# A change to a kernel

A Trainium2 kernel in raw Bass. Each change is traced through the code before it is run; then its result is given, and at the end why.

## The inputs

From the reference program:

~~~python
kernel_name = 'mk_seq_preln_d2_jaxref_r8_461a20'
~~~

The reference program's inputs, by name, type and shape:

~~~text
L0_attn_resid_pre: float32 [2, 1024, 256]
L0_attn_Wq: float32 [2048, 256]
L0_attn_Wk: float32 [2048, 256]
L0_attn_Wv: float32 [2048, 256]
L0_attn_Wo: float32 [256, 2048]
L0_ffn_w_gate_up: float32 [2048, 256]
L0_ffn_w_proj: float32 [256, 1024]
L1_attn_in_proj_weight: float32 [1024, 256]
L1_attn_conv1d_weight: float32 [512, 4]
L1_attn_x_proj_weight: float32 [160, 512]
L1_attn_dt_proj_weight: float32 [512, 128]
L1_attn_dt_proj_bias: float32 [512]
L1_attn_A_log: float32 [512, 16]
L1_attn_D: float32 [512]
L1_attn_out_proj_weight: float32 [256, 512]
L1_ffn_w_gate: float32 [256, 1024]
L1_ffn_w_up: float32 [256, 1024]
L1_ffn_w_down: float32 [1024, 256]
~~~

## The kernel

This version passes the check below. Parts that the changes do not touch are left out, as marked.

~~~python
import math
from contextlib import ExitStack
import numpy as np
import concourse.bass as bass
from concourse import mybir
F32 = mybir.dt.float32
F32R = mybir.dt.float32r
BF16 = mybir.dt.bfloat16
ACT = mybir.ActivationFunctionType
ALU = mybir.AluOpType
AX_X = mybir.AxisListType.X
P = 128
BANK = 512
B, S, D = 2, 1024, 256
KD = D // P
TILES = S // P
H, DH = 16, 128
PAIRS = H // 2
F = 4 * D
KF = F // P
GROUP = 64
DI, DN, DR, DC = 512, 16, 128, 4
DT = DI // P
CLIP = 1024.0
MASKED = -1.0e32
LN_EPS = 1e-5
RMS_EPS = float(np.finfo(np.float32).eps)
SCALE = 1.0 / math.sqrt(DH)
BIG = 3.0e38
def program(nc, x_in, slopes_in, wqk_in, wv_in, wo_in, wgu0_in, wp0_in, win_in, wx_in, wdt_in,
            wout_in, vec_in, alog_in, wgu1_in, wdn1_in, out):
    ctx = ExitStack()
    with ctx:
        def sem(name):
            return ctx.enter_context(nc.semaphore(name))
        def dram(name, shape, dt):
            return nc.dram_tensor(name, shape, dt).ap()
        def place(stack, name, shape, dt=F32):
            return stack.enter_context(nc.sbuf_tensor(name, shape, dt))
# ... lines 40 to 51 left out
        ps = ctx.enter_context(nc.psum_tensor("ps", [P, 8, BANK], F32))
# ... lines 53 to 56 left out
        NQ = KD * 2 * F + KF * D
        NG = NQ // GROUP
# ... lines 59 to 97 left out
        def causal_row(qt):
            return qt * (qt + 1) // 2 * P, (qt + 1) * P
# ... lines 100 to 112 left out
        f_ssq = place(mem, "f_ssq", [P, 2])
# ... lines 114 to 185 left out
        (fw_in, fw_hi, fw_lo, f_stat, f_mv, f_eps, f_rstd, f_xn_s, f_xt, f_xt_hi, f_xt_lo, f_gu, f_silu, f_hd,
         f_ss, f_ssp, f_inv_s, f_absd, f_step, f_sp, f_ht, f_ht_hi, f_ht_lo, f_dn, f_res, out_s) = (
            sem(n) for n in (
                "fw_in", "fw_hi", "fw_lo", "f_stat", "f_mv", "f_eps", "f_rstd", "f_xn", "f_xt_full", "f_xt_hi",
# ... lines 190 to 202 left out
        def phase_end(eng, me, number):
            eng.drain().then_inc(ends[me], 1)
            for other in ends:
                if other != me:
                    eng.wait_ge(ends[other], number)
        def passes(exact_weights=False):
            return ((0, 0), (1, 0)) if exact_weights else ((0, 0), (0, 1), (1, 0))
        def s_bank(n):
            return 2 * (n % 2)
        (PH_QUANT, PH_LN_A0, PH_A0, PH_O0, PH_LN_A1, PH_A1, PH_O1, PH_F0, PH_MW0, PH_M0, PH_MS0, PH_MP0,
         PH_MW1, PH_M1, PH_MS1, PH_MP1, PH_F1) = range(1, 18)
        LN_A, LN_M = (PH_LN_A0, PH_LN_A1), (PH_MW0, PH_MW1)
        @block.sync
        def _(sp):
# ... lines 217 to 230 left out
            for b in range(B):
# ... lines 232 to 234 left out
                def weights(q):
                    sp.dma_start(wqk_raw[:, :, :, :].rearrange("p k m c -> p (k m c)"),
                                 wqk_in[bass.ds(q, 1)].rearrange("o p n -> (o p) n")).then_inc(w_in, 16)
                    sp.dma_start(wv_raw[:, :, :].rearrange("p k c -> p (k c)"),
                                 wv_in[bass.ds(q, 1)].rearrange("o p n -> (o p) n")).then_inc(w_in, 16)
                def pair(q, load):
                    for u in range(2):
                        for g in range(2):
                            sp.wait_ge(z_read, (q + first) * 4 + (2 * u + g + 1 + 2))
                            sp.sem_inc(seen, 1)
                            sp.dma_start(z_dram[:, bass.ds((q * 2 + u) * S + g * BANK, BANK)],
                                         z_buf[:, g, :]).then_inc(z_st[g], 16)
                            if load and u == 0 and g == 0:
                                sp.wait_ge(w_lo_s, (q + first) * 2 + 4)
                                sp.sem_inc(seen, 1)
                                weights(q + 2)
                weights(0)
                sp.wait_ge(w_lo_s, first * 2 + 2)
                weights(1)
                with sp.Fori(0, PAIRS - 2) as q:
                    pair(q, True)
                pair(PAIRS - 2, False)
                pair(PAIRS - 1, False)
                sp.wait_ge(w_in, 32 * PAIRS * (b + 1))
                for g in range(2):
# ... lines 260 to 269 left out
            for b in range(B):
# ... lines 271 to 284 left out
                phase_end(sp, "sp", LN_M[b] + 1)
                with sp.Fori(0, DN // 2) as it:
                    for v in range(2):
                        sp.wait_ge(y_added, (it + (DN // 2) * b) * 6 + (3 * v + 3))
                        sp.sem_inc(seen, 1)
                        sp.wait_ge(hc_dve, (it + (DN // 2) * b) * 4 + (2 * v + 1))
                        sp.sem_inc(seen, 1)
                        sp.dma_start(m_B[:, v, :], bc_dram[bass.ds(it * 2 + (v + 2 * DN * b), 1), :]
                                     .broadcast_to([P, S])).then_inc(bc_in[v], 16)
# ... lines 294 to 300 left out
            sp.dma_start(f_raw2[:, :], wdn1_in).then_inc(fw_in, 16)
            with sp.Fori(0, B * TILES // 2) as it:
                sp.wait_ge(f_res, (it + B * TILES // 2) * 2 + 2 + 2)
                sp.sem_inc(seen, 1)
                sp.dma_start(out[bass.ds(it * 2 * P, 2 * P), :].rearrange("(t p) d -> p t d", p=P),
                             x[:, bass.ds(it * 2, 2), :]).then_inc(out_s, 16)
            sp.wait_ge(out_s, 16 * (B * TILES // 2))
        def pe_norm(pe, n, xn, LN=None):
            for half in range(2):
                for k in range(KD):
                    for t in range(4):
                        if k == 0:
                            pe.wait_ge(n_xn, TILES * n + 4 * half + t + 1)
                        mm = nc.tensor.transpose(ps[:, 2 * half + k, t * P:(t + 1) * P],
                                                 xn[:, 4 * half + t, k * P:(k + 1) * P], ident[:, :])
                    mm.then_inc(n_tp, 1)
        def base(p):
            return p * 20 + 8
        def use_of(k, last=False):
            if last:
                return k - 4
            return k - 4 + 2 * (k >= 8)
        QK_USE = (4, 5, 14, 15)
        NEXT_SCORES = 16
        def pe_qk(pe, p, m, count):
            pe.wait_ge(w_lo_s, p * 2 + 1)
            if count is not None:
                pe.wait_ge(s_read, count)
            u, kind = m // 2, m % 2
# ... lines 330 to 350 left out
        def score_cols(qt):
            n = (qt + 1) * P
            if n <= P:
                return 0, n, [(0, 2 * P)]
            if n <= BANK:
                return 0, n, [(0, n)]
            if n < BANK + 2 * P:
                return 2 * P, n, [(0, 2 * P), (2 * P, n)]
            return 0, n, [(0, BANK), (BANK, n)]
# ... lines 360 to 374 left out
        PT_FIRST = {(0, 0): 0, (0, 1): 4, (1, 0): 12, (1, 1): 16}
        def pe_values(pe, p, u, g, between):
            def row(r):
                return causal_row(4 * g + r)[0]
# ... lines 379 to 408 left out
        def pe_attention(pe, b):
            first = PAIRS * b
            def body(p, last):
                B0 = base(p)
                def score(k):
                    use = use_of(k, last)
                    return lambda: pe_scores(pe, p, k, None if k < 6 else B0 + (use - 1))
                def next_score(k):
                    return lambda: pe_scores(pe, p + 1, k, B0 + (NEXT_SCORES + k - 1))
                pe_v(pe, p)
                pe_values(pe, p, 0, 0, {0: [score(4), score(5)], 1: [score(6)], 2: [score(7)]})
                if not last:
                    for m in (0, 1):
                        pe_qk(pe, p + 1, m, B0 + (QK_USE[m] - 1))
                pe_values(pe, p, 0, 1, {1: [score(8)], 2: [score(9)], 3: [score(10)], 4: [score(11)]})
                pe_values(pe, p, 1, 0, {0: [score(12), score(13)], 1: [score(14)], 2: [score(15)]})
                if not last:
                    for m in (2, 3):
                        pe_qk(pe, p + 1, m, B0 + (QK_USE[m] - 1))
                pe_values(pe, p, 1, 1, {} if last else {i + 1: [next_score(i)] for i in range(4)})
            for m in range(4):
                pe_qk(pe, first, m, None if m < 2 else 20 * first + m - 1)
            for k in range(4):
                pe_scores(pe, first, k, 20 * first + 4 + k - 1)
            with pe.Fori(0, PAIRS - 1) as it:
                body(it + first, False)
            body(first + PAIRS - 1, True)
        def pe_out(pe, b):
            pe.wait_ge(wo_in_s, 32 * (b + 1))
            for t in range(TILES):
                cols = ps[:, t, 0:D]
                for h in range(H):
                    mm = nc.tensor.matmul(cols, z_sb[:, h, t * P:(t + 1) * P], wo_sb[:, h, :],
                                          start=(h == 0), stop=(h == H - 1))
                mm.then_inc(o_full, 1)
        def pe_ffn(pe, kind, n_bodies):
            first = kind * n_bodies
            exact = kind == 0
            def xt(p):
                for j in range(2):
                    pe.wait_ge(f_xn_s, p * 2 + (j + 1))
                    for k in range(KD):
                        mm = nc.tensor.transpose(ps[:, 4, j * D + k * P:j * D + (k + 1) * P],
                                                 f_xn[:, j, k * P:(k + 1) * P], ident[:, :])
                    mm.then_inc(f_xt, 1)
            def gate_up(p, j):
                pe.wait_ge(f_xt_lo, p + 1)
                for c in range(2):
                    s = 2 * j + c
                    pe.wait_ge(f_hd, p * 4 + (s + 1))
                    for half in range(2):
                        seq = [(a, w, k) for a, w in passes(exact) for k in range(KD)]
                        for i, (a, w, k) in enumerate(seq):
                            mm = nc.tensor.matmul(ps[:, 2 * (s % 2) + half, :],
                                                  (f_xh, f_xl)[a][:, j, k * P:(k + 1) * P],
                                                  (gu_hi, gu_lo)[w][:, k, half * F + c * BANK:half * F + (c + 1) * BANK],
                                                  start=(i == 0), stop=(i == len(seq) - 1))
                    mm.then_inc(f_gu, 1)
            def down(p, j):
                for q in range(2):
                    pe.wait_ge(f_ht_lo, p * 4 + (2 * j + q + 1))
                    if exact:
                        pe.wait_ge(f_hd, p * 4 + (2 * j + q + 1 + 2))
                    else:
                        pe.wait_ge(f_sp, (p - first) * 2 + (j + 1))
                    for i in range(4):
                        blk = 4 * q + i
                        mm = nc.tensor.transpose(ps[:, 5 + q, i * P:(i + 1) * P],
                                                 f_h[:, j, blk * P:(blk + 1) * P], ident[:, :])
                    mm.then_inc(f_ht, 1)
                pe.wait_ge(f_ht_lo, p * 4 + (2 * j + 2 + 2))
                pe.wait_ge(f_res, p * 2 + (j + 2))
                seq = [(a, w, k) for a, w in passes(exact) for k in range(KF)]
                for i, (a, w, k) in enumerate(seq):
                    mm = nc.tensor.matmul(ps[:, 7, j * D:(j + 1) * D], (f_hh, f_hl)[a][:, j, k * P:(k + 1) * P],
                                          (dn_hi, dn_lo)[w][:, k, :], start=(i == 0), stop=(i == len(seq) - 1))
                mm.then_inc(f_dn, 1)
            def body(p, last):
                gate_up(p, 0)
                gate_up(p, 1)
                if not last:
                    xt(p + 1)
                down(p, 0)
                down(p, 1)
            pe.wait_ge(fw_in, 32 * (kind + 1))
            if kind:
                pe.wait_ge(fw_lo, 2)
            xt(first)
            with pe.Fori(0, n_bodies - 1) as it:
                body(it + first, False)
            body(first + n_bodies - 1, True)
        def pe_mamba_pre(pe, b):
            for e in range(2 * DT):
                for c in range(2):
                    n = 2 * e + c
                    if n >= 8:
                        pe.wait_ge(m_in_read, 16 * b + n - 7)
                    seq = [(a, w, k) for a, w in passes() for k in range(KD)]
                    for i, (a, w, k) in enumerate(seq):
                        mm = nc.tensor.matmul(ps[:, n % 8, :], (win_hi, win_lo)[w][:, k, e * P:(e + 1) * P],
                                              (m_xh, m_xl)[a][:, k, c * BANK:(c + 1) * BANK],
                                              start=(i == 0), stop=(i == len(seq) - 1))
                    mm.then_inc(m_in_full, 1)
            pe.wait_ge(m_in_read, 16 * (b + 1))
            for c in range(2):
                for part, (lo_c, hi_c) in enumerate(((0, DR), (DR, DR + 2 * DN))):
                    for k in range(DT):
                        if c == 0 and part == 0:
                            pe.wait_ge(m_xc_lo, DT * b + k + 1)
                        for a, w in passes():
                            first = k == 0 and (a, w) == (0, 0)
                            mm = nc.tensor.matmul(ps[0:hi_c - lo_c, 2 * c + part, :],
                                                  (wx_hi, wx_lo)[w][:, k, lo_c:hi_c],
                                                  (xc_hi, xc_lo)[a][:, k, c * BANK:(c + 1) * BANK],
                                                  start=first, stop=(k == DT - 1 and (a, w) == (1, 0)))
                    mm.then_inc(m_xd_full, 1)
            for e in range(DT):
                if e == 2:
                    pe.wait_ge(m_xd_lo, 2 * (b + 1))
                    pe.wait_ge(m_xd_read, 4 * (b + 1))
                for c in range(2):
                    if e == 0:
                        pe.wait_ge(m_xd_lo, 2 * b + c + 1)
                    for i, (a, w) in enumerate(passes()):
                        mm = nc.tensor.matmul(ps[:, (4 + 2 * e + c) % 8, :], (wdt_hi, wdt_lo)[w][:, e * P:(e + 1) * P],
                                              (m_dl_h, m_dl_l)[a][:, c * BANK:(c + 1) * BANK],
                                              start=(i == 0), stop=(i == 2))
                mm.then_inc(m_dt_full, 1)
        def pe_mamba_post(pe, b):
            pe.wait_ge(y_lo, DT * (b + 1))
            for t in range(TILES):
                cols = ps[:, t, 0:D]
                seq = [(a, w, k) for a, w in passes() for k in range(DT)]
                for i, (a, w, k) in enumerate(seq):
                    mm = nc.tensor.matmul(cols, (m_yh, m_yl)[a][:, k, t * P:(t + 1) * P],
                                          (wout_hi, wout_lo)[w][:, k, :], start=(i == 0), stop=(i == len(seq) - 1))
                mm.then_inc(m_o_full, 1)
# ... lines 546 to 581 left out
        def act_norm(act, n, hi):
            for half in range(2):
                for k in range(KD):
                    act.wait_ge(n_tp, 4 * n + 2 * half + k + 1)
                    nc.scalar.activation(hi[:, k, half * BANK:(half + 1) * BANK], ps[:, 2 * half + k, :],
                                         ACT.Copy).then_inc(n_hi, 1)
        def act_attention(act, b):
            first = PAIRS * b
            flat4, flat3 = "p a b c -> p (a b c)", "p a b -> p (a b)"
            def split_qk(p):
                act.wait_ge(w_in, p * 32 + 32)
                nc.scalar.activation(wqk_hi[:, :, :, :].rearrange(flat4), wqk_raw[:, :, :, :].rearrange(flat4),
                                     ACT.Copy).then_inc(w_hi_s, 1)
            def split_v(p):
                nc.scalar.activation(wv_hi[:, :, :].rearrange(flat3), wv_raw[:, :, :].rearrange(flat3),
                                     ACT.Copy).then_inc(w_hi_s, 1)
            def qk(p, m, use):
                act.wait_ge(s_full, use + 1)
                nc.scalar.activation(qk_hi[:, m, :], ps[:, s_bank(m):s_bank(m) + 2, :].rearrange("p a n -> p (a n)"),
                                     ACT.Copy, scale=SCALE if m % 2 == 0 else 1.0).then_inc(hi_done, 1)
            def v(p, m):
                act.wait_ge(v_full, p * 2 + (m + 1))
                act.wait_ge(pv_done, p * 24 + 3)
                nc.scalar.activation(v_sb[:, 4 * m:4 * m + 4, :].rearrange("p t n -> p (t n)"),
                                     ps[:, s_bank(m):s_bank(m) + 2, :].rearrange("p a n -> p (a n)"),
                                     ACT.Copy).then_inc(v_read, 1)
            def exps(p, k):
                at, n = causal_row(k % 8)
                act.wait_ge(masked, p * 16 + (k + 1))
                nc.scalar.activation(prob[:, at:at + n], prob[:, at:at + n], ACT.Exp, bias=nmax[:, k:k + 1],
                                     scale=-1.0, accum_out=rsum[:, k:k + 1]).then_inc(exp_done, 1)
            def pts(p, u, g, j):
                idx = PT_FIRST[u, g] + j
                act.wait_ge(pt_full, p * 24 + (idx + 1))
                act.wait_ge(pv_done, p * 24 + (idx + 1))
                r0 = max(0, j - 4 * g)
                nc.scalar.activation(pt[:, idx % 3, r0 * P:BANK], ps[:, 4 + idx % 2, r0 * P:BANK],
                                     ACT.Copy).then_inc(pt_read, 1)
            def z(p, u, g):
                act.wait_ge(pv_done, p * 24 + (PT_FIRST[u, g] + 4 * (g + 1) + 3))
                act.wait_ge(z_st[g], p * 32 + (16 * u + 16))
                nc.scalar.activation(z_buf[:, g, :], ps[:, 6 + g, :], ACT.Copy).then_inc(z_read, 1)
            def body(p, last):
                B0 = base(p)
                if not last:
                    split_qk(p + 1)
                v(p, 0)
                v(p, 1)
                for u in range(2):
                    pts(p, u, 0, 0)
                    exps(p, 8 * u + 4)
                    pts(p, u, 0, 1)
                    exps(p, 8 * u + 5)
                    pts(p, u, 0, 2)
                    pts(p, u, 0, 3)
                    z(p, u, 0)
                    exps(p, 8 * u + 6)
                    exps(p, 8 * u + 7)
                    if not last:
                        if u == 0:
                            split_v(p + 1)
                        for m in (2 * u, 2 * u + 1):
                            qk(p + 1, m, B0 + QK_USE[m])
                    for j in range(8):
                        pts(p, u, 1, j)
                        if 1 <= j <= 4 and not (last and u == 1):
                            exps(p if u == 0 else p + 1, 8 + j - 1 if u == 0 else j - 1)
                    z(p, u, 1)
            split_qk(first)
            split_v(first)
            for m in range(4):
                qk(first, m, 20 * first + m)
            for k in range(4):
                exps(first, k)
            with act.Fori(0, PAIRS - 1) as it:
                body(it + first, False)
            body(first + PAIRS - 1, True)
        def act_ffn(act, kind, n_bodies):
            first = kind * n_bodies
            def xt_hi(p):
                act.wait_ge(f_xt, p * 2 + 2)
                nc.scalar.activation(f_xh[:, :, :].rearrange("p j d -> p (j d)"), ps[:, 4, :],
                                     ACT.Copy).then_inc(f_xt_hi, 1)
            def silu(p, s):
                act.wait_ge(f_gu, p * 4 + (s + 1))
                nc.scalar.activation(f_sg[:, s % 2, :], ps[:, 2 * (s % 2), :], ACT.Silu).then_inc(f_silu, 1)
            def after(p, j):
                act.wait_ge(f_hd, p * 4 + (2 * j + 2 + 2))
                if kind == 0:
                    if j == 1:
                        act.wait_ge(f_ss, p * 2 + 1)
                    nc.scalar.activation(f_sq[:, j, :], f_h[:, j, :], ACT.Square,
                                         accum_out=f_ssq[:, j:j + 1]).then_inc(f_ss, 1)
                else:
                    nc.scalar.activation(f_abs[:, j, :], f_h[:, j, :], ACT.Abs).then_inc(f_absd, 1)
            def ht_hi(p, j):
                for q in range(2):
                    act.wait_ge(f_ht, p * 4 + (2 * j + q + 1))
                    nc.scalar.activation(f_hh[:, j, q * BANK:(q + 1) * BANK], ps[:, 5 + q, :],
                                         ACT.Copy).then_inc(f_ht_hi, 1)
            def body(p, last):
                for s in range(4):
                    silu(p, s)
                    if s == 1:
                        after(p, 0)
                after(p, 1)
                if not last:
                    xt_hi(p + 1)
                ht_hi(p, 0)
                ht_hi(p, 1)
            if kind:
                act.wait_ge(fw_in, 64)
                nc.scalar.activation(gu_hi[:, :, :].rearrange("p k n -> p (k n)"), f_raw[:, :], ACT.Copy).then_inc(fw_hi, 1)
                nc.scalar.activation(dn_hi[:, :, :].rearrange("p k n -> p (k n)"), f_raw2[:, :], ACT.Copy).then_inc(fw_hi, 1)
            xt_hi(first)
            with act.Fori(0, n_bodies - 1) as it:
                body(it + first, False)
            body(first + n_bodies - 1, True)
        def mamba_weights():
            flat3 = "p k n -> p (k n)"
            nx = DT * (DR + 2 * DN)
            return ((m_wraw[:, :], win_hi[:, :, :].rearrange(flat3), win_lo[:, :, :].rearrange(flat3)),
                    (m_wraw[:, 0:nx], wx_hi[:, :, :].rearrange(flat3), wx_lo[:, :, :].rearrange(flat3)),
                    (m_wraw[:, nx:nx + DI], wdt_hi[:, :], wdt_lo[:, :]),
                    (m_delta[:, 0, 0:DT * D], wout_hi[:, :, :].rearrange(flat3), wout_lo[:, :, :].rearrange(flat3)))
        def act_mamba_weights(act, b):
            for n, (raw, hi, _) in enumerate(mamba_weights()):
                act.wait_ge(mw_in, 64 * b + 16 if n == 0 else 64 * (b + 1))
                nc.scalar.activation(hi, raw, ACT.Copy).then_inc(mw_hi, 1)
        def act_mamba_pre(act, b):
            act.wait_ge(m_pad, b + 1)
            for e in range(2 * DT):
                for c in range(2):
                    act.wait_ge(m_in_full, 16 * b + 2 * e + c + 1)
                    bank = ps[:, (2 * e + c) % 8, :]
                    if e < DT:
                        if e >= 2:
                            act.wait_ge(m_conv, DT * b + e - 1)
                        nc.scalar.activation(m_xp[:, e % 2, DC - 1 + c * BANK:DC - 1 + (c + 1) * BANK], bank,
                                             ACT.Copy).then_inc(m_in_read, 1)
                    else:
                        nc.scalar.activation(m_z[:, e - DT, c * BANK:(c + 1) * BANK], bank,
                                             ACT.Silu).then_inc(m_in_read, 1)
            for e in range(DT):
                act.wait_ge(m_conv, DT * b + e + 1)
                nc.scalar.activation(m_xc[:, e, :], m_delta[:, e, :], ACT.Silu).then_inc(m_silu, 1)
                act.wait_ge(m_silu, DT * b + e + 1)
                nc.scalar.activation(xc_hi[:, e, :], m_xc[:, e, :], ACT.Copy).then_inc(m_xc_hi, 1)
# ... lines 730 to 749 left out
        def act_mamba_scan(act, b):
            with act.Fori(0, DN // 2) as it:
                for v in range(2):
                    for e in range(DT):
                        n = (it + (DN // 2) * b) * 8 + (4 * v + e)
                        act.wait_ge(scan_done, n + 1)
                        nc.scalar.activation(m_da[:, e % 2, :], m_delta[:, e, :], ACT.Exp,
                                             scale=negA[:, bass.ds(it * 8 + (4 * v + e), 1)]).then_inc(da_done, 1)
        def act_mamba_post(act, b):
            for e in range(DT):
                act.wait_ge(yz_done, DT * b + e + 1)
                nc.scalar.activation(m_yh[:, e, :], m_y[:, e, :], ACT.Copy).then_inc(y_hi, 1)
        @block.scalar
        def _(act):
# ... lines 764 to 767 left out
            nc.scalar.activation(negA[:, :], alog[:, :], ACT.Exp).then_inc(q_act, 1)
            act.sem_inc(pt_read, 2)
            act.sem_inc(z_read, 2)
            for n in range(12):
                act.wait_ge(q_tp, n + 1)
# ... lines 773 to 810 left out
        def dve_attention(dve, b):
            first = PAIRS * b
            def head_bias(p, u):
                if not isinstance(p, int) or p != first:
                    dve.wait_ge(masked, (p - 1) * 16 + (8 * u + 8))
                nc.vector.tensor_scalar(bias[:, u, :], ramp[:, :], slopes[:, bass.ds((p - first) * 2 + u, 1)],
                                        None, ALU.mult).then_inc(bias_ready, 1)
# ... lines 818 to 826 left out
            def scores(p, k, use):
# ... lines 828 to 834 left out
                dve.wait_ge(s_read, use + 1)
                dve.sem_inc(seen, 1)
                nc.vector.tensor_tensor_reduce(out=tile, in0=tile, in1=bias[:, k // 8, S - n:S], scale=-1.0,
                                               scalar=BIG, op0=ALU.add, op1=ALU.min,
                                               accum_out=nmax[:, k:k + 1]).then_inc(masked, 1)
            def recip(p, k):
                dve.wait_ge(exp_done, p * 16 + (k + 1))
                nc.vector.reciprocal(rinv[:, k:k + 1], rsum[:, k:k + 1]).then_inc(recip_done, 1)
            def four(p, k0, use0):
                for i in range(4):
                    scores(p, k0 + i, use0 + i)
                    if i:
                        recip(p, k0 + i - 1)
                recip(p, k0 + 3)
            def body(p, last):
                B0 = base(p)
                four(p, 4, B0)
                if not last:
                    head_bias(p + 1, 0)
                    qk(p + 1, 0)
                    qk(p + 1, 1)
                four(p, 8, B0 + use_of(8, last))
                four(p, 12, B0 + use_of(12, last))
                if not last:
                    head_bias(p + 1, 1)
                    qk(p + 1, 2)
                    qk(p + 1, 3)
                    four(p + 1, 0, B0 + NEXT_SCORES)
            dve.wait_ge(const_in, 16 * b + 48)
            dve.wait_ge(pool_const, 2 * b + 7)
            head_bias(first, 0)
            head_bias(first, 1)
            for m in range(4):
                qk(first, m)
            four(first, 0, 20 * first + 4)
            with dve.Fori(0, PAIRS - 1) as it:
                body(it + first, False)
            body(first + PAIRS - 1, True)
        def dve_residual(dve, b, full, added):
            for t in range(TILES):
                dve.wait_ge(full, TILES * b + t + 1)
                nc.vector.tensor_tensor(x[:, b * TILES + t, :], ps[:, t, 0:D],
                                        x[:, b * TILES + t, :], ALU.add).then_inc(added, 1)
        def dve_ffn(dve, kind, n_bodies):
            first = kind * n_bodies
            def norm(p):
                for j in range(2):
                    row = x[:, bass.ds((p - first) * 2 + j, 1), :].rearrange("p o d -> p (o d)")
                    nc.vector.bn_stats(stats[:, j, :], row).then_inc(f_stat, 1)
                for j in range(2):
                    dve.wait_ge(f_stat, p * 2 + (j + 1))
                    dve.sem_inc(seen, 1)
                    nc.vector.bn_aggr(mv[:, j, :], stats[:, j, :]).then_inc(f_mv, 1)
                for j in range(2):
                    row = x[:, bass.ds((p - first) * 2 + j, 1), :].rearrange("p o d -> p (o d)")
                    dve.wait_ge(f_rstd, p + 1)
                    nc.vector.tensor_scalar(f_xn[:, j, :], row, mv[:, j, 0:1], rstd[:, j:j + 1],
                                            ALU.subtract, ALU.mult).then_inc(f_xn_s, 1)
            def xt_lo(p):
                dve.wait_ge(f_xt_hi, p + 1)
                nc.vector.tensor_tensor(f_xl[:, :, :].rearrange("p j d -> p (j d)"), ps[:, 4, :],
                                        f_xh[:, :, :].bitcast(F32).rearrange("p j d -> p (j d)"),
                                        ALU.subtract).then_inc(f_xt_lo, 1)
            def hidden(p, s):
                j, c = s // 2, s % 2
                dve.wait_ge(f_silu, p * 4 + (s + 1))
                nc.vector.tensor_tensor(f_h[:, j, c * BANK:(c + 1) * BANK], ps[:, 2 * (s % 2) + 1, :],
                                        f_sg[:, s % 2, :], ALU.mult).then_inc(f_hd, 1)
            def sparse(p, j):
                a = f_abs[:, j, :].rearrange("p (g e) -> p g e", e=4)
                h = f_h[:, j, :].rearrange("p (g e) -> p g e", e=4)
                step = [0]
                def did(ins):
                    ins.then_inc(f_step, 1)
                    step[0] += 1
                def settle():
                    dve.wait_ge(f_step, (p - first) * 18 + (9 * j + step[0]))
                dve.wait_ge(f_absd, (p - first) * 2 + (j + 1))
                if j == 1:
                    dve.wait_ge(f_sp, (p - first) * 2 + 1)
                did(nc.vector.tensor_tensor(c1[:, :, :], a[:, :, 0:3], a[:, :, 1:4], ALU.is_ge))
                did(nc.vector.tensor_tensor(c2[:, :, :], a[:, :, 0:2], a[:, :, 2:4], ALU.is_ge))
                did(nc.vector.tensor_tensor(c3[:, :], a[:, :, 0], a[:, :, 3], ALU.is_ge))
                settle()
                did(nc.vector.tensor_tensor(u12[:, :, :], c1[:, :, 0:2], c2[:, :, :], ALU.add))
                did(nc.vector.tensor_tensor(t2[:, :], c1[:, :, 1], c2[:, :, 0], ALU.add))
                did(nc.vector.tensor_tensor(v3[:, :], c1[:, :, 2], c2[:, :, 1], ALU.add))
                settle()
                did(nc.vector.tensor_tensor(w0[:, :], u12[:, :, 0], c3[:, :], ALU.add))
                did(nc.vector.tensor_tensor(w3[:, :], v3[:, :], c3[:, :], ALU.add))
                nc.vector.tensor_tensor(k12[:, :, 0], u12[:, :, 1], c1[:, :, 0], ALU.is_gt)
                did(nc.vector.tensor_tensor(k12[:, :, 1], c1[:, :, 2], t2[:, :], ALU.is_ge))
                settle()
                nc.vector.scalar_tensor_tensor(h[:, :, 0], w0[:, :], 1.5, h[:, :, 0], ALU.is_ge, ALU.mult)
                nc.vector.scalar_tensor_tensor(h[:, :, 3], w3[:, :], 1.5, h[:, :, 3], ALU.is_le, ALU.mult)
                nc.vector.tensor_tensor(h[:, :, 1:3], k12[:, :, :], h[:, :, 1:3], ALU.mult).then_inc(f_sp, 1)
            def ht_lo(p, j):
                for q in range(2):
                    dve.wait_ge(f_ht_hi, p * 4 + (2 * j + q + 1))
                    cols = slice(q * BANK, (q + 1) * BANK)
                    nc.vector.tensor_tensor(f_hl[:, j, cols], ps[:, 5 + q, :], f_hh[:, j, cols].bitcast(F32),
                                            ALU.subtract).then_inc(f_ht_lo, 1)
            def residual(p, j):
                row = x[:, bass.ds((p - first) * 2 + j, 1), :].rearrange("p o d -> p (o d)")
                dve.wait_ge(f_dn, p * 2 + (j + 1))
                if kind == 0:
                    dve.wait_ge(f_inv_s, p * 2 + (j + 1))
                    nc.vector.scalar_tensor_tensor(row, ps[:, 7, j * D:(j + 1) * D], f_inv[:, j:j + 1], row,
                                                   ALU.mult, ALU.add).then_inc(f_res, 1)
                else:
                    nc.vector.tensor_tensor(row, ps[:, 7, j * D:(j + 1) * D], row, ALU.add).then_inc(f_res, 1)
            def body(p, last):
                hidden(p, 0)
                hidden(p, 1)
                if kind:
                    sparse(p, 0)
                hidden(p, 2)
                hidden(p, 3)
                if not last:
                    norm(p + 1)
                if kind:
                    sparse(p, 1)
                if not last:
                    xt_lo(p + 1)
                ht_lo(p, 0)
                residual(p, 0)
                ht_lo(p, 1)
                residual(p, 1)
            norm(first)
            if kind:
                for n, (lo, raw, hi) in enumerate(((gu_lo, f_raw, gu_hi), (dn_lo, f_raw2, dn_hi))):
                    dve.wait_ge(fw_hi, n + 1)
                    nc.vector.tensor_tensor(lo[:, :, :].rearrange("p k n -> p (k n)"), raw[:, :],
                                            hi[:, :, :].bitcast(F32).rearrange("p k n -> p (k n)"),
                                            ALU.subtract).then_inc(fw_lo, 1)
            xt_lo(first)
            with dve.Fori(0, n_bodies - 1) as it:
                body(it + first, False)
            body(first + n_bodies - 1, True)
        def dve_mamba_weights(dve, b):
            for n, (raw, hi, lo) in enumerate(mamba_weights()):
                dve.wait_ge(mw_hi, 4 * b + n + 1)
                nc.vector.tensor_tensor(lo, raw, hi.bitcast(F32), ALU.subtract).then_inc(mw_lo, 1)
        def dve_mamba_pre(dve, b):
            for s in range(2):
                mm = nc.vector.memset(m_xp[:, s, 0:DC - 1], 0.0)
            mm.then_inc(m_pad, 1)
            for e in range(DT):
                dve.wait_ge(m_in_read, 16 * b + 2 * e + 2)
                for w in range(DC):
                    tap = conv_w[:, e * DC + w:e * DC + w + 1]
                    src = m_xp[:, e % 2, w:w + S]
                    if w == 0:
                        nc.vector.tensor_scalar(m_delta[:, e, :], src, tap, None, ALU.mult).then_inc(m_tap, 1)
                    else:
                        dve.wait_ge(m_tap, (DC - 1) * (DT * b + e) + w)
                        nc.vector.scalar_tensor_tensor(m_delta[:, e, :], src, tap, m_delta[:, e, :], ALU.mult,
                                                       ALU.add).then_inc(m_tap if w < DC - 1 else m_conv, 1)
            for e in range(DT):
                dve.wait_ge(m_xc_hi, DT * b + e + 1)
                nc.vector.tensor_tensor(xc_lo[:, e, :], m_xc[:, e, :], xc_hi[:, e, :].bitcast(F32),
                                        ALU.subtract).then_inc(m_xc_lo, 1)
            for c in range(2):
                dve.wait_ge(m_xd_read, 4 * b + 2 * c + 1)
                cols = slice(c * BANK, (c + 1) * BANK)
                nc.vector.tensor_tensor(m_dl_l[:, cols], ps[:, 2 * c, :], m_dl_h[:, cols].bitcast(F32),
                                        ALU.subtract).then_inc(m_xd_lo, 1)
            dve.wait_ge(m_xd_full, 4 * (b + 1))
            k = 0
            def did(ins):
                nonlocal k
                ins.then_inc(m_sp, 1)
                k += 1
                dve.wait_ge(m_sp, 6 * DT * b + k)
# ... lines 1009 to 1018 left out
        def dve_mamba_scan(dve, b):
            with dve.Fori(0, DN // 2) as it:
                for v in range(2):
                    for e in range(DT):
# ... lines 1023 to 1041 left out
                    dve.wait_ge(hc_dve, g * 2 + 6)
                    dve.sem_inc(seen, 1)
        def dve_mamba_post(dve, b):
            for e in range(DT):
                nc.vector.tensor_tensor(m_y[:, e, :], m_y[:, e, :], m_z[:, e, :], ALU.mult).then_inc(yz_done, 1)
            for e in range(DT):
                dve.wait_ge(y_hi, DT * b + e + 1)
                nc.vector.tensor_tensor(m_yl[:, e, :], m_y[:, e, :], m_yh[:, e, :].bitcast(F32),
                                        ALU.subtract).then_inc(y_lo, 1)
            dve_residual(dve, b, m_o_full, m_o_added)
        @block.vector
        def _(dve):
            G3 = "p (g e) -> p g e"
            def groups(t):
                return t[:, :].rearrange(G3, e=GROUP)
            def per_group(t):
                return t[:, :].unsqueeze(2).broadcast_to([P, NG, GROUP])
# ... lines 1059 to 1080 left out
            nc.vector.tensor_scalar(negA[:, :], negA[:, :], -1.0, None, ALU.mult)
            dve.sem_inc(f_res, 2)
            dve.sem_inc(f_ht_lo, 2)
            dve.sem_inc(f_hd, 2)
            dve.sem_inc(scan_done, 2)
            dve.wait_ge(x_in_s, 32)
            phase_end(dve, "dve", PH_QUANT)
# ... lines 1088 to 1107 left out
        def pool_norm(pool, n):
            pool.wait_ge(n_mv, TILES * (n + 1))
            nc.gpsimd.tensor_scalar(rstd[:, :], mv[:, :, 1], LN_EPS, None, ALU.add).then_inc(n_eps, 1)
            pool.wait_ge(n_eps, n + 1)
            nc.gpsimd.tensor_tensor(rstd[:, :], rstd[:, :], half_neg[:, :], ALU.pow).then_inc(n_rstd, 1)
        def pool_attention(pool, b):
            first = PAIRS * b
            def split_qk(p):
                flat = "p a b c -> p (a b c)"
                pool.wait_ge(w_hi_s, p * 2 + 1)
                nc.gpsimd.tensor_tensor(wqk_lo[:, :, :, :].rearrange(flat), wqk_raw[:, :, :, :].rearrange(flat),
                                        wqk_hi[:, :, :, :].bitcast(F32).rearrange(flat),
                                        ALU.subtract).then_inc(w_lo_s, 1)
            def split_v(p):
                flat = "p a b -> p (a b)"
                pool.wait_ge(w_hi_s, p * 2 + 2)
                nc.gpsimd.tensor_tensor(wv_lo[:, :, :].rearrange(flat), wv_raw[:, :, :].rearrange(flat),
                                        wv_hi[:, :, :].bitcast(F32).rearrange(flat),
                                        ALU.subtract).then_inc(w_lo_s, 1)
            def norm(p, k):
                at, n = causal_row(k % 8)
                pool.wait_ge(recip_done, p * 16 + (k + 1))
                pool.sem_inc(seen, 1)
                nc.gpsimd.tensor_scalar(prob[:, at:at + n], prob[:, at:at + n], rinv[:, k:k + 1], 1.0,
                                        ALU.mult, ALU.mult).then_inc(norm_done, 1)
            def body(p, last):
                if not last:
                    split_qk(p + 1)
                for k in range(4, 16):
                    norm(p, k)
                    if k == 7 and not last:
                        split_v(p + 1)
                if not last:
                    for k in range(4):
                        norm(p + 1, k)
            split_qk(first)
            split_v(first)
            for k in range(4):
                norm(first, k)
            with pool.Fori(0, PAIRS - 1) as it:
                body(it + first, False)
            body(first + PAIRS - 1, True)
        def pool_ffn(pool, kind, n_bodies):
            first = kind * n_bodies
            def norm(p):
                pool.wait_ge(f_mv, p * 2 + 2)
                pool.sem_inc(seen, 1)
                nc.gpsimd.tensor_scalar(rstd[:, 0:2], mv[:, 0:2, 1], LN_EPS, None, ALU.add).then_inc(f_eps, 1)
                pool.wait_ge(f_eps, p + 1)
                nc.gpsimd.tensor_tensor(rstd[:, 0:2], rstd[:, 0:2], half_neg[:, 0:2], ALU.pow).then_inc(f_rstd, 1)
            def body(p, last):
                if kind == 0:
                    for j in range(2):
                        pool.wait_ge(f_ss, p * 2 + (j + 1))
                        pool.wait_ge(f_res, p * 2 + (j + 1))
                        pool.sem_inc(seen, 1)
                        nc.gpsimd.tensor_scalar(f_inv[:, j:j + 1], f_ssq[:, j:j + 1], 1.0 / F, RMS_EPS,
                                                ALU.mult, ALU.add).then_inc(f_ssp, 1)
                        pool.wait_ge(f_ssp, p * 2 + (j + 1))
                        nc.gpsimd.tensor_tensor(f_inv[:, j:j + 1], f_inv[:, j:j + 1], half_neg[:, 0:1],
                                                ALU.pow).then_inc(f_inv_s, 1)
                if not last:
                    norm(p + 1)
            norm(first)
            with pool.Fori(0, n_bodies - 1) as it:
                body(it + first, False)
            body(first + n_bodies - 1, True)
        def pool_mamba_scan(pool, b):
            with pool.Fori(0, DN // 2) as it:
                for v in range(2):
                    for e in range(DT - 1):
                        n = (it + (DN // 2) * b) * 8 + (4 * v + e)
                        g = (it + (DN // 2) * b) * 2 + v
                        pool.wait_ge(scan_done, n + 3)
                        ins = nc.gpsimd.tensor_tensor(m_h[:, e, :], m_h[:, e, :], m_C[:, v, :], ALU.mult)
                        ins.then_inc(hc_done, 1)
                        pool.wait_ge(hc_done, g * 3 + (e + 1))
                        nc.gpsimd.tensor_tensor(m_y[:, e, :], m_y[:, e, :], m_h[:, e, :],
                                                ALU.add).then_inc(y_added, 1)
        @block.gpsimd
        def _(pool):
            nc.gpsimd.memset(ident[:, :], 0.0).then_inc(pool_const, 1)
            nc.gpsimd.memset(ident_bf[:, :], 0.0).then_inc(pool_const, 1)
            pool.wait_ge(pool_const, 2)
            for m in (ident, ident_bf):
                nc.gpsimd.affine_select(out=m[:, :], in_=m[:, :], compare_op=ALU.not_equal, fill=1.0, base=0,
                                        pattern=[[-1, P]], channel_multiplier=1).then_inc(pool_const, 1)
            nc.gpsimd.memset(half_neg[:, :], -0.5).then_inc(pool_const, 1)
            pool.sem_inc(pv_done, 3)
            pool.sem_inc(y_added, 6)
            pool.sem_inc(hc_dve, 4)
            pool.sem_inc(z_st0, 16)
            pool.sem_inc(z_st1, 16)
            phase_end(pool, "pool", PH_QUANT)
            for b in range(B):
                pool_norm(pool, b)
                nc.gpsimd.iota(ramp[:, :], [[1, S]], base=-(S - P), channel_multiplier=0,
                               allow_small_or_imprecise_dtypes=True).then_inc(pool_const, 1)
                pool.wait_ge(pool_const, 2 * b + 6)
                nc.gpsimd.affine_select(out=ramp[:, :], in_=ramp[:, :], compare_op=ALU.is_ge, fill=MASKED,
                                        base=S - P, pattern=[[-1, S]], channel_multiplier=1).then_inc(pool_const, 1)
                phase_end(pool, "pool", LN_A[b])
                pool_attention(pool, b)
                phase_end(pool, "pool", LN_A[b] + 1)
                phase_end(pool, "pool", LN_A[b] + 2)
            pool_ffn(pool, 0, B * TILES // 2)
            phase_end(pool, "pool", PH_F0)
            for b in range(B):
                pool_norm(pool, B + b)
                phase_end(pool, "pool", LN_M[b])
                phase_end(pool, "pool", LN_M[b] + 1)
                pool_mamba_scan(pool, b)
                phase_end(pool, "pool", LN_M[b] + 2)
                phase_end(pool, "pool", LN_M[b] + 3)
            pool_ffn(pool, 1, B * TILES // 2)
def _alibi_slopes(n):
    start = 2 ** (-2 ** (-(math.log2(n) - 3)))
    return [start * start ** i for i in range(n)]
def kernel(L0_attn_resid_pre, L0_attn_Wq, L0_attn_Wk, L0_attn_Wv, L0_attn_Wo, L0_ffn_w_gate_up, L0_ffn_w_proj,
           L1_attn_in_proj_weight, L1_attn_conv1d_weight, L1_attn_x_proj_weight, L1_attn_dt_proj_weight,
           L1_attn_dt_proj_bias, L1_attn_A_log, L1_attn_D, L1_attn_out_proj_weight, L1_ffn_w_gate, L1_ffn_w_up,
           L1_ffn_w_down):
    import concourse.bacc as bacc
    from concourse.bass_utils import run_bass_kernel_spmd
    def rows(w):
        w = np.asarray(w)
        return w.reshape(-1, P, w.shape[1]).transpose(1, 0, 2).reshape(P, -1)
    def channels(v):
        v = np.asarray(v).reshape(DT, P, -1)
        return v.transpose(1, 0, 2).reshape(P, -1)
    def pairs(*ws):
        w = np.stack([np.asarray(w) for w in ws]).reshape(len(ws), PAIRS, 2 * DH, KD, P)
        return w.transpose(1, 4, 3, 0, 2).reshape(PAIRS, P, -1)
# ... lines 1241 to 1258 left out
    arrays = {n: np.ascontiguousarray(a) for n, a in arrays.items()}
    nc = bacc.Bacc("TRN2", target_bir_lowering=False, num_devices=1)
    args = [nc.dram_tensor(n, a.shape, mybir.dt.from_np(a.dtype), kind="ExternalInput").ap()
            for n, a in arrays.items()]
    out = nc.dram_tensor("out", (B * S, D), F32, kind="ExternalOutput").ap()
# ... lines 1264 to 1267 left out
~~~

## The check

Each version is built for the chip and then run in the instruction-level simulator with its race detector on. The run must end, and the outputs must be finite and agree with the reference within bounds. A version can fail by a data race, a semaphore race, a deadlock, NaN or inf, wrong values, a read of memory that it has not written, or a refusal by the build. The simulator fills memory that was never written with NaN and refuses most reads of bytes that still belong to an earlier tile.

## Change 1, to the kernel above

~~~diff
--- before.py
+++ after.py
@@ -464,7 +464,7 @@
                                                   (gu_hi, gu_lo)[w][:, k, half * F + c * BANK:half * F + (c + 1) * BANK],
                                                   start=(i == 0), stop=(i == len(seq) - 1))
                     mm.then_inc(f_gu, 1)
-            def down(p, j):
+            def hidden_t(p, j):
                 for q in range(2):
                     pe.wait_ge(f_ht_lo, p * 4 + (2 * j + q + 1))
                     if exact:
@@ -476,6 +476,7 @@
                         mm = nc.tensor.transpose(ps[:, 5 + q, i * P:(i + 1) * P],
                                                  f_h[:, j, blk * P:(blk + 1) * P], ident[:, :])
                     mm.then_inc(f_ht, 1)
+            def down(p, j):
                 pe.wait_ge(f_ht_lo, p * 4 + (2 * j + 2 + 2))
                 pe.wait_ge(f_res, p * 2 + (j + 2))
                 seq = [(a, w, k) for a, w in passes(exact) for k in range(KF)]
@@ -483,20 +484,29 @@
                     mm = nc.tensor.matmul(ps[:, 7, j * D:(j + 1) * D], (f_hh, f_hl)[a][:, j, k * P:(k + 1) * P],
                                           (dn_hi, dn_lo)[w][:, k, :], start=(i == 0), stop=(i == len(seq) - 1))
                 mm.then_inc(f_dn, 1)
-            def body(p, last):
+            def body(p, begin=False, end=False):
                 gate_up(p, 0)
+                if not begin:
+                    hidden_t(p - 1, 1)
+                    down(p - 1, 0)
                 gate_up(p, 1)
-                if not last:
+                if not end:
                     xt(p + 1)
-                down(p, 0)
-                down(p, 1)
+                hidden_t(p, 0)
+                if not begin:
+                    down(p - 1, 1)
             pe.wait_ge(fw_in, 32 * (kind + 1))
             if kind:
                 pe.wait_ge(fw_lo, 2)
             xt(first)
-            with pe.Fori(0, n_bodies - 1) as it:
-                body(it + first, False)
-            body(first + n_bodies - 1, True)
+            body(first, begin=True)
+            with pe.Fori(1, n_bodies - 1) as it:
+                body(it + first)
+            final = first + n_bodies - 1
+            body(final, end=True)
+            hidden_t(final, 1)
+            down(final, 0)
+            down(final, 1)
         def pe_mamba_pre(pe, b):
             for e in range(2 * DT):
                 for c in range(2):
@@ -670,6 +680,7 @@
                 if kind == 0:
                     if j == 1:
                         act.wait_ge(f_ss, p * 2 + 1)
+                    act.wait_ge(f_ssp, p * 2 + (j + 1))
                     nc.scalar.activation(f_sq[:, j, :], f_h[:, j, :], ACT.Square,
                                          accum_out=f_ssq[:, j:j + 1]).then_inc(f_ss, 1)
                 else:
@@ -679,24 +690,28 @@
                     act.wait_ge(f_ht, p * 4 + (2 * j + q + 1))
                     nc.scalar.activation(f_hh[:, j, q * BANK:(q + 1) * BANK], ps[:, 5 + q, :],
                                          ACT.Copy).then_inc(f_ht_hi, 1)
-            def body(p, last):
-                for s in range(4):
-                    silu(p, s)
-                    if s == 1:
-                        after(p, 0)
-                after(p, 1)
-                if not last:
+            def body(p, begin=False, end=False):
+                silu(p, 0)
+                silu(p, 1)
+                if not begin:
+                    ht_hi(p - 1, 1)
+                after(p, 0)
+                silu(p, 2)
+                silu(p, 3)
+                if not end:
                     xt_hi(p + 1)
                 ht_hi(p, 0)
-                ht_hi(p, 1)
+                after(p, 1)
             if kind:
                 act.wait_ge(fw_in, 64)
                 nc.scalar.activation(gu_hi[:, :, :].rearrange("p k n -> p (k n)"), f_raw[:, :], ACT.Copy).then_inc(fw_hi, 1)
                 nc.scalar.activation(dn_hi[:, :, :].rearrange("p k n -> p (k n)"), f_raw2[:, :], ACT.Copy).then_inc(fw_hi, 1)
             xt_hi(first)
-            with act.Fori(0, n_bodies - 1) as it:
-                body(it + first, False)
-            body(first + n_bodies - 1, True)
+            body(first, begin=True)
+            with act.Fori(1, n_bodies - 1) as it:
+                body(it + first)
+            body(first + n_bodies - 1, end=True)
+            ht_hi(first + n_bodies - 1, 1)
         def mamba_weights():
             flat3 = "p k n -> p (k n)"
             nx = DT * (DR + 2 * DN)
@@ -877,7 +892,7 @@
                                         x[:, b * TILES + t, :], ALU.add).then_inc(added, 1)
         def dve_ffn(dve, kind, n_bodies):
             first = kind * n_bodies
-            def norm(p):
+            def norm_stats(p):
                 for j in range(2):
                     row = x[:, bass.ds((p - first) * 2 + j, 1), :].rearrange("p o d -> p (o d)")
                     nc.vector.bn_stats(stats[:, j, :], row).then_inc(f_stat, 1)
@@ -885,6 +900,7 @@
                     dve.wait_ge(f_stat, p * 2 + (j + 1))
                     dve.sem_inc(seen, 1)
                     nc.vector.bn_aggr(mv[:, j, :], stats[:, j, :]).then_inc(f_mv, 1)
+            def norm(p):
                 for j in range(2):
                     row = x[:, bass.ds((p - first) * 2 + j, 1), :].rearrange("p o d -> p (o d)")
                     dve.wait_ge(f_rstd, p + 1)
@@ -943,23 +959,29 @@
                                                    ALU.mult, ALU.add).then_inc(f_res, 1)
                 else:
                     nc.vector.tensor_tensor(row, ps[:, 7, j * D:(j + 1) * D], row, ALU.add).then_inc(f_res, 1)
-            def body(p, last):
+            def body(p, begin=False, end=False):
                 hidden(p, 0)
+                if not end:
+                    norm_stats(p + 1)
                 hidden(p, 1)
+                if not begin:
+                    ht_lo(p - 1, 1)
                 if kind:
                     sparse(p, 0)
+                if not end:
+                    norm(p + 1)
+                if not begin:
+                    residual(p - 1, 0)
                 hidden(p, 2)
                 hidden(p, 3)
-                if not last:
-                    norm(p + 1)
+                if not end:
+                    xt_lo(p + 1)
+                ht_lo(p, 0)
                 if kind:
                     sparse(p, 1)
-                if not last:
-                    xt_lo(p + 1)
-                ht_lo(p, 0)
-                residual(p, 0)
-                ht_lo(p, 1)
-                residual(p, 1)
+                if not begin:
+                    residual(p - 1, 1)
+            norm_stats(first)
             norm(first)
             if kind:
                 for n, (lo, raw, hi) in enumerate(((gu_lo, f_raw, gu_hi), (dn_lo, f_raw2, dn_hi))):
@@ -968,9 +990,14 @@
                                             hi[:, :, :].bitcast(F32).rearrange("p k n -> p (k n)"),
                                             ALU.subtract).then_inc(fw_lo, 1)
             xt_lo(first)
-            with dve.Fori(0, n_bodies - 1) as it:
-                body(it + first, False)
-            body(first + n_bodies - 1, True)
+            body(first, begin=True)
+            with dve.Fori(1, n_bodies - 1) as it:
+                body(it + first)
+            final = first + n_bodies - 1
+            body(final, end=True)
+            ht_lo(final, 1)
+            residual(final, 0)
+            residual(final, 1)
         def dve_mamba_weights(dve, b):
             for n, (raw, hi, lo) in enumerate(mamba_weights()):
                 dve.wait_ge(mw_hi, 4 * b + n + 1)
@@ -1156,6 +1183,8 @@
                 pool.wait_ge(f_eps, p + 1)
                 nc.gpsimd.tensor_tensor(rstd[:, 0:2], rstd[:, 0:2], half_neg[:, 0:2], ALU.pow).then_inc(f_rstd, 1)
             def body(p, last):
+                if not last:
+                    norm(p + 1)
                 if kind == 0:
                     for j in range(2):
                         pool.wait_ge(f_ss, p * 2 + (j + 1))
@@ -1163,11 +1192,9 @@
                         pool.sem_inc(seen, 1)
                         nc.gpsimd.tensor_scalar(f_inv[:, j:j + 1], f_ssq[:, j:j + 1], 1.0 / F, RMS_EPS,
                                                 ALU.mult, ALU.add).then_inc(f_ssp, 1)
-                        pool.wait_ge(f_ssp, p * 2 + (j + 1))
+                        pool.wait_ge(f_ssp, p * 2 + (j + 1 + 2))
                         nc.gpsimd.tensor_tensor(f_inv[:, j:j + 1], f_inv[:, j:j + 1], half_neg[:, 0:1],
                                                 ALU.pow).then_inc(f_inv_s, 1)
-                if not last:
-                    norm(p + 1)
             norm(first)
             with pool.Fori(0, n_bodies - 1) as it:
                 body(it + first, False)
@@ -1195,6 +1222,7 @@
             nc.gpsimd.memset(half_neg[:, :], -0.5).then_inc(pool_const, 1)
             pool.sem_inc(pv_done, 3)
             pool.sem_inc(y_added, 6)
+            pool.sem_inc(f_ssp, 2)
             pool.sem_inc(hc_dve, 4)
             pool.sem_inc(z_st0, 16)
             pool.sem_inc(z_st1, 16)
~~~

### Trace

1. The diff, in order.
- `pe_ffn`: `down` splits into `hidden_t` (banks 5, 6, `f_ht`) and `down` (bank 7, `f_dn`). The body becomes skewed by one, with a peeled first body, `Fori(1, n_bodies - 1)`, and an epilogue.
- `act_ffn`: `after` gains a wait on `f_ssp`. `ht_hi(p - 1, 1)` moves into body p, and `after(p, 1)` goes last.
- `dve_ffn`: `norm` splits into `norm_stats` (`stats`, `mv`) and `norm` (`f_xn`). Both residuals and `ht_lo(.., 1)` move one body later.
- `pool_ffn`: `norm(p + 1)` moves first, and the own wait on `f_ssp` rises by 2.
- `block.gpsimd`: `pool.sem_inc(f_ssp, 2)` is added.

2. Trip counts. `n_bodies` is 8. PE, ACT and DVE run body 0, then 1..6, then 7; Pool runs 0..6, then 7. For kind 1 the values are 8..15. With `it` = 1, `residual(p - 1, 0)` addresses row (0)*2 = 0; with `it` = 6, `norm_stats(p + 1)` reaches row 15. The epilogue residuals write rows 14 and 15. Every row is covered once and stays in range.

3. Does gate/up still respect banks 0..3? `pe.wait_ge(f_hd, p * 4 + (s + 1))` with the initial 2 needs 4p+s-1 hiddens, so slot s-2 has been drained. Since `hidden` waits for `silu`, ACT has also left the bank pair and `f_sg[s%2]` is free. The order of hiddens is unchanged.

4. Can `f_h` be overwritten before its transposes, now that `hidden_t(p-1,1)` runs in body p? `hidden(p,2)` needs `silu(p,2)`, which needs `f_gu` of slot 2. PE issues that in `gate_up(p,1)`, after `hidden_t(p-1,1)`; the Trainium skill's tensor page says matmuls complete in program order. `hidden(p,0)` follows `gate_up(p,0)`, which follows `hidden_t(p-1,0)`. On ACT, `after(p-1,1)` precedes `silu(p,0)`, and that queue is strict FIFO. The half is free.

5. Banks 5 and 6. For item n = 4p+2j+q, `pe.wait_ge(f_ht_lo, p * 4 + (2 * j + q + 1))` less 2 needs n-1 completed, that is items 0..n-2, the previous user of the same bank. The `ht_lo` order on DVE is (p-1,1), (p,0), (p,1), still ascending; ACT and PE agree. `hidden_t` reads finished data: kind 0 needs 4p+2j+q+1 hiddens, kind 1 needs `f_sp` at 2(p-first)+j+1, one per ordered `sparse`.

6. `f_hh` and `f_hl`. `ht_hi(p,0)` waits for `hidden_t(p,0)`, which PE issues after `down(p-1,0)`, the last reader of half 0. `ht_hi(p-1,1)` waits for `hidden_t(p-1,1)`, behind `down(p-2,1)` at the end of body p-1. `ht_lo` follows `f_ht_hi` by the same chain. DVE's earlier `ht_lo(p-1,0)` read of `f_hh` ends before `down(p-1,0)`, which waits on `f_ht_lo`.

7. Bank 7. `down(p,j)` needs `f_res` ≥ 2p+j+2, that is 2p+j residuals, all earlier ones. So `down(p-1,1)` starts only after `residual(p-1,0)`, and `down(p,0)` only after `residual(p-1,1)`. No engine meets another there, and the second half's start flag hits no open group.

8. Bank 4, `f_xh`, `f_xl`, `f_xn`. `xt(p+1)` follows `gate_up(p,1)`, which waited for `f_xt_lo` ≥ p+1, so both readers of bank 4 are done. `xt_hi(p+1)` waits for those transposes, behind the last matmuls on `f_xh`/`f_xl`. `norm(p+1)` follows `hidden(p,1)`, reached only after `xt(p)` finished.

9. Norm temporaries. `norm_stats(p+1)` overwrites `stats` and `mv` while Pool could still read `mv`? The earlier `norm(p)` waited `f_rstd` ≥ p+1, after both Pool instructions, and its own DVE reads are followed by `xt_lo(p)`, whose chain waits on `f_xn_s`. Pool overwrites `rstd` only after `f_mv` for p+1. `norm(p+1)` reads `mv` after `f_rstd`, which Pool raised after `f_mv`; the same-engine read is fenced through Pool.

10. The `f_ssp` counts. The initial value is 2. `after(p,j)` waits 2p+j+1, so 2p+j-1 Pool reads are done, including item 2(p-1)+j, the last reader of `f_ssq[:, j]`. At p=0 the values 1 and 2 are met by the initial inc. Pool's own wait 2p+j+3 equals 2 plus items through its own, hence `f_inv` is written before the pow. Only Pool increments it, and kind 1 never uses it. `f_inv[:, j]` needs `f_res` ≥ 2p+j+1, that is `residual(p-1,j)` done.

11. Does `after(p,0)` need an `f_ss` wait against `after(p-1,1)`? They write different columns and different `f_sq[:, j, :]`. Reuse of the same half is ordered by step 10, since Pool's item (p-1,j) itself waited on `f_ss`.

12. Sparse. Could `sparse(p,0)` overwrite `c1` or `w0` while `sparse(p-1,1)` reads them? `ht_lo(p-1,1)` stands between; its chain runs `f_ht_hi`, `f_ht`, then PE's `f_sp` wait. `f_step` stays nine per call in ascending order. `after(p,j)` overwrites `f_abs` after hiddens of body p, queued behind `sparse(p-1,j)`.

13. Cycle check, steady p.
- PE: `hidden_t(p-1,1)` needs `sparse(p-1,1)` and `ht_lo(p-1,0)`, both DVE body p-1; `down(p-1,0)` needs `residual(p-2,1)`, its end.
- ACT: `ht_hi(p-1,1)` needs only PE work after `gate_up(p,0)`. `after(p,0)` needs Pool item (p-1,0), which needs `residual(p-2,0)`; `after(p,1)` needs item (p-1,1), which needs `residual(p-2,1)`.
- DVE: `norm(p+1)` needs Pool to finish body p-1, so `after(p-1,1)` and `residual(p-2,1)`, all earlier. `residual(p-1,0)` needs `down(p-1,0)`, before `gate_up(p,1)`. `ht_lo(p,0)` needs `hidden_t(p,0)`, before `down(p-1,1)`, which needs `ht_lo(p-1,1)` and `residual(p-1,0)`. `residual(p-1,1)` comes last.
- Pool: `norm(p+1)` needs `norm_stats(p+1)`, before any wait on item (p,0).
Every edge points backwards.

14. Ends. Body 7 omits `xt`, `norm_stats`, `norm` and `xt_lo` together. The epilogue pairs `hidden_t`, `ht_hi`, `ht_lo`, then two downs and two residuals. The output store waits for 2(it+8)+4, both residuals of its pair, and rows are still read only by their own norm before that.

15. Unprinted buffer placements cannot be judged; no new tensor is added. The riskiest new access is `after(p, j)` rewriting `f_ssq` beside Pool, closed by `act.wait_ge(f_ssp, p * 2 + (j + 1))` with the initial 2. No race, cycle or stale read was found, so the forecast is a pass.

Verdict before the run: it passes the check (chance of passing: 86 in 100).

### Result

The version passed the check.

## Why change 1 passed

A near version failed with a data race:

~~~text
RaceCondition: Single-core race (core 0)
WRITE(f_ssq) without proper synchronization with prior op READ(f_ssq) which is Pool instruction #311, but this WRITE is only synchronized with Pool instructions through #310.
Prior Instruction I-8179 :  PL TensorScalarPtr out=[dt.float32@f_inv_set:[[2, 128], [1, 1]]] in=[dt.float32@f_ssq_set:[[2, 128], [1, 1]], 0.0009765625, 0.00000011920928955078125] op0=AluOpType.mult reverse0=False op1=AluOpType.add reverse1=False apply_transpose=False is_tensor_scalar_addr=False is_scalar_tensor_tensor=False is_tensor_tensor_scan=False negate_second_output=False  update:S[f_meansq]++1
[cut]
~~~

From that version to this one:

~~~diff
--- before.py
+++ after.py
@@ -681,4 +681,5 @@
                     if j == 1:
                         act.wait_ge(f_ss, p * 2 + 1)
+                    act.wait_ge(f_ssp, p * 2 + (j + 1))
                     nc.scalar.activation(f_sq[:, j, :], f_h[:, j, :], ACT.Square,
                                          accum_out=f_ssq[:, j:j + 1]).then_inc(f_ss, 1)
@@ -1192,5 +1193,5 @@
                         nc.gpsimd.tensor_scalar(f_inv[:, j:j + 1], f_ssq[:, j:j + 1], 1.0 / F, RMS_EPS,
                                                 ALU.mult, ALU.add).then_inc(f_ssp, 1)
-                        pool.wait_ge(f_ssp, p * 2 + (j + 1))
+                        pool.wait_ge(f_ssp, p * 2 + (j + 1 + 2))
                         nc.gpsimd.tensor_tensor(f_inv[:, j:j + 1], f_inv[:, j:j + 1], half_neg[:, 0:1],
                                                 ALU.pow).then_inc(f_inv_s, 1)
@@ -1222,4 +1223,5 @@
             pool.sem_inc(pv_done, 3)
             pool.sem_inc(y_added, 6)
+            pool.sem_inc(f_ssp, 2)
             pool.sem_inc(hc_dve, 4)
             pool.sem_inc(z_st0, 16)
~~~

The most fragile place is `f_ssq`, which ACT rewrites in `after(p, j)` and Pool reads in its `1.0 / F` `tensor_scalar`. In the starting kernel the protection was indirect. `residual(p - 1, j)` waited on `f_inv_s` and came before the hiddens of body p on DVE, and `after(p, j)` waited for those hiddens through `f_hd`. In the skewed order `residual(p - 1, 0)` follows `hidden(p, 1)`, and Pool's `norm(p)` now comes before its item (p-1, 0), so `f_hd` no longer covers Pool's read of column 0.

The near version lacked the new wait. Its message names a write of `f_ssq` against Pool instruction #311's read (I-8179), with synchronization only through #310. It does not print the writer; that is likely the accumulator output of `after`.

`act.wait_ge(f_ssp, p * 2 + (j + 1))` restores the order. With the initial 2, it needs 2p+j-1 Pool reads, the last being item (p-1, j). Pool's own wait rises to 2p+j+3, that is 2 plus the reads through its own, so `f_inv` is still written before the pow. The deciding rule, that an overwrite must be ordered after another engine's last read of the same bytes, directly or through other engines' waits, comes from the message and the code.

The trace in hindsight. Step 10 decided it: it recounted both `f_ssp` waits against `pool.sem_inc(f_ssp, 2)` and found the last reader of the same `f_ssq` column covered, with 1 and 2 met at p=0. Step 13 showed that the new ACT wait adds no cycle, since item (p-1, 1) needs `residual(p-2, 1)` and `after(p-1, 1)`, both earlier. Step 15 left the unprinted buffer placements open; the pass settles them and the left-out lines for the simulator only, and the chip was not run.

To carry over. When a software-pipelining change moves a consumer such as `residual` later, recheck each small buffer whose reuse was ordered only through that consumer, and count whether the remaining or added wait includes the last reader of the same column.
